# A change to a kernel

A Trainium2 kernel in raw Bass. Each change is traced through the code before it is run; then its result is given, and at the end why.

## The inputs

The reference program's inputs, by name, type and shape:

~~~text
x: float32 [4, 512, 512]
ctx_2048: float32 [4, 1024, 512]
L0_xattn_Wq: float32 [512, 512]
L0_xattn_Wg: float32 [512, 512]
L0_xattn_bg: float32 [512]
L0_xattn_Wkv: float32 [1024, 512]
L0_xattn_Wo: float32 [512, 512]
L0_ffn_Wr: float32 [512, 8]
L0_ffn_We: float32 [8, 512, 512]
L0_ffn_be: float32 [8, 512]
~~~

## The kernel

This version passes the check below. Parts that the changes do not touch are left out, as marked.

~~~python
from contextlib import ExitStack
import concourse.bass as bass
from concourse import mybir
F32 = mybir.dt.float32
F32R = mybir.dt.float32r
BF16 = mybir.dt.bfloat16
U32 = mybir.dt.uint32
I32 = mybir.dt.int32
ALU = mybir.AluOpType
ACT = mybir.ActivationFunctionType
AX_X = mybir.AxisListType.X
P = 128
HEADS = 16
ATTN_EPS = 1e-6
NORM_EPS = 1e-5
def xattn_moe_kernel(nc, x, ctx_in, wq_t, wg_t, bg, wkv_t, wo_t, wr, we, be, out):
    B, L, D = x.shape
    S = ctx_in.shape[1]
    E = we.shape[0]
    KT = D // P
    ST = S // P
    TT = L // P
    G = D // P
    HG = HEADS // G
    HD = D // HEADS
    CW = P + HG
    HC = HD + 1
    assert L == D == 512 and ST == 8 and TT == KT == 4 and E == 8
    W = D + 2 * E
    GATES, TOKEN, PADDED = D, D + E, D + E + 1
    ROWS = B * L + P
    PAIRS = 2 * B * L
    M0 = (2 * (B - 1) * L - E * (P - 1) + P - 1) // P
    M_ALL = PAIRS // P + E - 1
    M1 = M_ALL - M0
    STEPS = B * L // P
    assert M0 == 17 and M_ALL == 39
    XS, YS = 4, 4
    xs_dram = nc.dram_tensor("xs", [E * ROWS + YS * P, W], F32, kind="Internal").ap()
    wx_dram = nc.dram_tensor("we_halves", [E, P, 2 * KT * D], F32, kind="Internal").ap()
    out_rows = out.rearrange("b l d -> (b l) d")
    with ExitStack() as stack:
        def sb(name, shape, dt=F32):
            return stack.enter_context(nc.sbuf_tensor(name, shape, dt))
        def sem(name):
            return stack.enter_context(nc.semaphore(name))
        R = sb("R", [P, 2 * E, KT, D], F32R)
        WK, WV, WQ, WG, WO = range(5)
        W_AT = [2, 4, 6, 8, 12]
        def w_hi(n):
            return R[:, W_AT[n], :, :]
        def w_lo(n):
            return R[:, W_AT[n] + 1, :, :]
# ... lines 54 to 65 left out
        BUF = 4 * D + G * 2 * CW + 2 * D
# ... lines 67 to 72 left out
        be_all = wraw[:, :, :, :].rearrange("p s t d -> p (s t) d")
        khat = sb("khat", [P, 2, D])
        y_sb = [khat[:, 0, :], khat[:, 1, :], expk[:, 0, :], expk[:, 1, :]]
# ... lines 76 to 88 left out
        before = sb("before", [P, P], BF16)
# ... lines 90 to 131 left out
        xidx = sb("xidx", [P, TT, 2], U32)
        w_sel = sb("w_sel", [P, 2 * YS])
        out_idx = sb("out_idx", [P, 2 * YS], U32)
        used = sb("used", [P, 1 + E])
        shift_e = sb("shift_e", [P, E])
        nt = sb("nt", [P, 1 + E])
        tb = sb("tb", [P, E])
        last_t = sb("last_t", [P, 1])
        tile_t = sb("tile_t", [P, M1])
        tile_e = sb("tile_e", [P, M1])
        tile_b = sb("tile_b", [P, M1])
        tile_expert = sb("tile_expert", [P, M_ALL], I32)
        tile_row = sb("tile_row", [P, M_ALL], I32)
        tile_alone = sb("tile_alone", [P, M_ALL], I32)
        pad_row = sb("pad_row", [P, E], I32)
        tp = [stack.enter_context(nc.psum_tensor(f"tp{i}", [P, KT, P], F32)) for i in range(2)]
        pj = [stack.enter_context(nc.psum_tensor(f"pj{i}", [P, D], F32)) for i in range(4)]
        kvb = [stack.enter_context(nc.psum_tensor(f"kvb{i}", [P, D], F32)) for i in range(2)]
        marks = gate[:, :, :].rearrange("p t d -> p (t d)").bitcast(BF16)[:, 0:2 * E * P].rearrange("p (t e c) -> p t e c", t=2, e=E)
        late_z = [a[:, :].rearrange("p (k c) -> p k c", k=KT) for a in kvb]
        kvp = kvb[0][:, 0:G * HC].rearrange("p (g c) -> p g c", g=G)
        w_loaded = [sem(f"w_loaded{i}") for i in range(2 * 4 + 3)]
        ctx_first = sem("ctx_first")
        small_loaded, x_loaded, be_loaded = sem("small_loaded"), sem("x_loaded"), sem("be_loaded")
        ctx_loaded = [sem(f"ctx_loaded{i}") for i in range(2)]
        x2_stored = sem("x2_stored")
        scattered = [sem(f"scattered{i}") for i in range(TT)]
        padded, ends_known = sem("padded"), sem("ends_known")
        xs_loaded = [sem(f"xs_loaded{i}") for i in range(XS)]
        added = [sem(f"added{i}") for i in range(YS)]
        paid, y_scaled = sem("paid"), sem("y_scaled")
        kept, pads_marked, pads_found = sem("kept"), sem("pads_marked"), sem("pads_found")
        e_loaded = [sem(f"e_loaded{i}") for i in range(2)]
        wx_low, wx_stored = sem("wx_low"), sem("wx_stored")
        consts, zeroed = sem("consts"), sem("zeroed")
        N_CONSTS = 11 + 2 + 2 * TT + 2
        w_high, w_low = sem("w_high"), sem("w_low")
        e_high, we_ready = sem("e_high"), sem("we_ready")
        first_loaded = [sem(f"first_loaded{k}") for k in range(KT)]
        first_high, first_low = sem("first_high"), sem("first_low")
        planned = sem("planned")
        dve_step, pool_step = sem("dve_step"), sem("pool_step")
        dve_passed, pool_passed = sem("dve_passed"), sem("pool_passed")
        PER = {
            "t_c": ST, "h_c": ST, "l_c": ST, "t_x": TT, "h_x": TT, "l_x": TT, "t_a": TT, "h_a": TT, "l_a": TT,
            "t_z": TT, "h_z": TT, "k": ST, "v": ST, "kv": ST, "q": G, "g": TT, "at": TT, "wo": TT,
            "logit": TT, "prefix": TT, "expk": ST, "khat": ST, "v_copied": ST, "kvbd": 1,
            "expq": G, "qhat": G, "biased": TT, "gate": TT, "mean_x": 1, "scale_x": 1, "xn": TT, "ag": TT,
            "x2": TT, "mean_x2": TT, "scale_x2": TT, "x2n": TT, "logit_copied": TT, "gap": TT, "egap": TT, "picked": TT,
            "ranked": TT, "slot": TT,
        }
        SEMS = {name: sem(name) for name in PER}
        def nth(name, b, i):
            return (b + 1) * PER[name] + i + 1
        MOE = {name: sem(name) for name in ("t_m", "h_m", "l_m", "m_done", "y_copied")}
        def mth(m):
            return m + 3
        KEYS = []
# ... lines 190 to 200 left out
        QUERIES = [("Q", "", g) for g in range(G)]
# ... lines 202 to 204 left out
        TP_USES, PJ_USES = [], []
# ... lines 206 to 212 left out
        TP_USES = TP_USES[-1:] + TP_USES[:-1]
        assert TP_USES[0] == ("l_c", 0, 0) and len(TP_USES) % 2 == 0 and len(PJ_USES) % 4 == 0
        def place(uses, name, i, second=0):
            return [use[:2] for use in uses].index((name, i)) + second
        def tp_bank(name, i):
            return tp[place(TP_USES, name, i) % 2]
        def halves(kind, i):
            if kind == "x":
                return xT_hi[:, :, i * P:(i + 1) * P], xT_lo[:, :, i * P:(i + 1) * P]
            hi, lo = (ctxT_hi, ctxT_lo) if kind == "c" else (agT_hi, agT_lo)
            return hi[:, i % 2, :, :], lo[:, i % 2, :, :]
        def pj_bank(name, i, second=0):
            return pj[place(PJ_USES, name, i, second) % 4]
        CHUNKS = {}
# ... lines 227 to 230 left out
        def chunk_loaded(u):
            return w_loaded[u if u < 2 * KT else 2 * KT + u // KT - 2]
        def tiles(m):
            return [("T", "m", m + 1), ("M", "", m)]
        START = tiles(0) + [("T", "z", 0), ("T", "z", 1)] + tiles(1) + [("L", "", 0), ("T", "z", 2)] + tiles(2)
# ... lines 236 to 242 left out
        def _(sp):
            srcs = [wkv_t[:, 0:D], wkv_t[:, D:2 * D], wq_t, wg_t, wo_t]
            def load_w_chunks(n):
                for k in range(KT):
                    sp.dma_start(w_raw[n][:, k, :], srcs[n][k * P:(k + 1) * P, :]).then_inc(chunk_loaded(KT * n + k), 16)
            def load_w(n):
                sp.dma_start(w_raw[n], srcs[n].rearrange("(k p) d -> p k d", p=P)).then_inc(chunk_loaded(KT * n), 16)
            def ctx_pair(b, j):
                sp.wait_ge(SEMS["t_c"], nth("t_c", b, 2 * j - 3))
                sp.dma_start(ctx_raw[:, j % 2, :, :],
                             ctx_in[b, 2 * j * P:(2 * j + 2) * P, :].rearrange("(t p) d -> p t d", p=P)).then_inc(ctx_loaded[j % 2], 16)
            def store_x2(b):
                sp.wait_ge(SEMS["x2"], nth("x2", b, TT - 1))
                sp.dma_start(out_rows[bass.ds(b * L, L), :].rearrange("(t p) d -> p t d", p=P), x2[:, :, :]).then_inc(x2_stored, 16)
            def load_x(b):
                sp.dma_start(x_raw, x[b, :, :].rearrange("(t p) d -> p t d", p=P)).then_inc(x_loaded, 16)
# ... lines 259 to 280 left out
            def load_tile(m):
                row = sp.value_load(tile_row[0:1, m:m + 1], min_val=0, max_val=E * ROWS + (YS - 1) * P)
                if m >= XS:
                    sp.wait_ge(MOE["t_m"], mth(m - XS))
                    sp.wait_ge(paid, m - XS + 1)
                sp.dma_start(xs_raw[:, m % XS, :], xs_dram[bass.ds(row, P), :]).then_inc(xs_loaded[m % XS], 16)
            def load_halves(e):
                sp.wait_ge(wx_stored, 16 * 2 * e)
                sp.wait_ge(we_ready, 16 * e)
                sp.dma_start(R[:, 2 * e:2 * e + 2, :, :].rearrange("p a k d -> p (a k d)").bitcast(F32), wx_dram[e, :, :]).then_inc(we_ready, 16)
# ... lines 291 to 294 left out
            sp.wait_ge(wx_stored, 16 * 2 * (E - 1))
            sp.dma_start(be_all[:, 0:4, :], be[0:4, :].rearrange("(a e) d -> a e d", a=1).broadcast_to((P, 4, D))).then_inc(be_loaded, 16)
            sp.wait_ge(SEMS["q"], nth("q", B - 1, G - 1))
            load_halves(3)
            sp.wait_ge(consts, N_CONSTS)
            sp.dma_start(xs_dram[E * ROWS:E * ROWS + YS * P, D:W].rearrange("(s p) c -> p s c", p=P), spare[:, :, :]).then_inc(padded, 16)
            sp.wait_ge(planned, 1)
            for t in range(TT):
# ... lines 303 to 317 left out
            for m in range(M0 - 3, M0):
                for e in range(3 * (m - M0 + 3), min(3 * (m - M0 + 4), E)):
                    row = sp.value_load(pad_row[0:1, e:e + 1], min_val=0, max_val=E * ROWS - P)
                    sp.dma_start(xs_dram[bass.ds(row, P), :], zeros[:, :]).then_inc(padded, 16)
                load_tile(m)
            for s in range(YS):
                sp.wait_ge(added[s], 16)
            sp.wait_ge(padded, 16 * E + 16)
            sp.wait_ge(planned, 2)
# ... lines 327 to 331 left out
        def _(pool):
# ... lines 333 to 336 left out
            def link(ins):
                n_step[0] += 1
                ins.then_inc(pool_step, 1)
                pool.wait_ge(pool_step, n_step[2] * n_step[1] + n_step[0])
            def passed():
                pool.sem_inc(pool_passed, 1)
# ... lines 343 to 389 left out
            def scatter(b, t):
                pool.wait_ge(SEMS["slot"], nth("slot", b, t))
                passed()
                for j in range(2):
                    nc.gpsimd.indirect_dma_start(out=xs_dram[:, :], out_offset=bass.IndirectOffsetOnAxis(ap=xidx[:, t, j:j + 1], axis=0),
                                                 in_=rows[t], in_offset=None).then_inc(scattered[t], 16)
            def scale(k, t0, n, name, b, i):
                pool.wait_ge(SEMS["mean" + name], nth("mean" + name, b, i))
                passed()
                link(nc.gpsimd.tensor_tensor(rstd[:, k, t0:t0 + n], rstd[:, k, t0:t0 + n], mhalf[:, 0:n], ALU.pow))
                nc.gpsimd.tensor_tensor(shift[:, k, t0:t0 + n], shift[:, k, t0:t0 + n], rstd[:, k, t0:t0 + n],
                                        ALU.mult).then_inc(SEMS["scale" + name], 1)
            def load_expert(e, h):
                pool.dma_start(e_raw[:, 2 * h:2 * h + 2, :],
                               we[e, h * 2 * P:(h + 1) * 2 * P, :].rearrange("(k p) f -> p k f", p=P)).then_inc(e_loaded[h], 16)
            def load_expert_at(e, h):
                pool.dma_start(e_raw[:, 2 * h:2 * h + 2, :],
                               we[bass.ds(e, 1), h * 2 * P:(h + 1) * 2 * P, :].rearrange("a (k p) f -> p (a k) f", p=P)).then_inc(e_loaded[h], 16)
            def load_first(k):
                pool.dma_start(num[:, k % 2, 0:D], we[0, k * P:(k + 1) * P, :]).then_inc(first_loaded[k], 16)
            def cut_first(k):
                pool.wait_ge(first_loaded[k], 16)
                nc.gpsimd.tensor_copy(R[:, 0, k, :], num[:, k % 2, 0:D]).then_inc(first_high, 1)
                pool.wait_ge(first_high, k + 1)
                nc.gpsimd.tensor_tensor(R[:, 1, k, :], num[:, k % 2, 0:D], R[:, 0, k, :].bitcast(F32),
                                        ALU.subtract).then_inc(first_low, 1)
                pool.wait_ge(first_low, k + 1)
# ... lines 417 to 430 left out
            pool.wait_ge(zeroed, 1)
            for s in range(YS):
                pool.dma_start(xs_dram[bass.ds(E * ROWS + s * P, P), 0:D], zeros[:, 0:D]).then_inc(added[s], 16)
            pool.wait_ge(w_low, 2 * KT)
            pool.wait_ge(consts, N_CONSTS)
# ... lines 436 to 441 left out
            pool.sem_inc(we_ready, 16)
            scale(0, 0, TT, "_x", 0, 0)
            pool.wait_ge(w_low, 5 * KT)
            load_expert(1, 0)
# ... lines 446 to 449 left out
            with pool.Fori(0, B - 1) as b:
                n_step[1:] = [per, b]
                load_expert_at(2 * b + 2, 0)
                load_expert_at(2 * b + 2, 1)
                cut_to_dram(2 * b + 2, 0)
                load_expert_at(2 * b + 3, 0)
                cut_to_dram(2 * b + 2, 1)
                load_expert_at(2 * b + 3, 1)
                for t in range(TT):
                    scale(1, t, 1, "_x2", b, t)
                cut_to_dram(2 * b + 3, 0)
                scatter(b, 0)
                scatter(b, 1)
                scale(0, 0, TT, "_x", b + 1, 0)
                scatter(b, 2)
                scatter(b, 3)
                cut_to_dram(2 * b + 3, 1)
                assert n_step[0] == start + per
            n_step[:] = [start + per * (B - 1), 0, 0]
            last = B - 1
            for t in range(TT):
                scale(1, t, 1, "_x2", last, t)
            def add_rows(m):
                slot = m % YS
                if m == 0:
                    pool.wait_ge(x2_stored, 16 * B)
                if m == M0:
                    pool.wait_ge(x2_stored, 16 * B + 16)
                pool.wait_ge(y_scaled, m + 1)
                if m >= 1:
                    alone = pool.value_load(tile_alone[0:1, m:m + 1], min_val=0, max_val=16)
                    for d in range(1, min(m, YS - 1) + 1):
                        pool.wait_ge(added[(m - d) % YS], alone + 16 * ((m - d) // YS + 1))
                passed()
                nc.gpsimd.indirect_dma_start(out=out_rows[:, :], out_offset=bass.IndirectOffsetOnAxis(ap=out_idx[:, m % (2 * YS):m % (2 * YS) + 1], axis=0),
                                             in_=y_sb[slot], in_offset=None, compute_op=ALU.add).then_inc(added[slot], 16)
            for step, kind, i in START:
                if step == "M":
                    if i == M0 + 2:
                        pool.wait_ge(planned, 2)
                    if i >= 2:
                        add_rows(i - 2)
                elif step == "K":
                    scatter(last, i)
            add_rows(M_ALL - 2)
            add_rows(M_ALL - 1)
            for s in range(YS):
                pool.wait_ge(added[s], 16 * ((M_ALL - 1 - s) // YS + 2))
        @block.scalar
        def _(act):
            for name in ("h_c", "h_x", "h_a", "h_z", "expk", "v_copied", "expq", "gate", "xn", "x2n", "egap"):
                act.sem_inc(SEMS[name], PER[name])
            act.sem_inc(MOE["h_m"], 2)
            def high_w(u):
                act.wait_ge(chunk_loaded(u), 16)
                nc.scalar.copy(w_hi(u // KT)[:, u % KT, :], w_raw[u // KT][:, u % KT, :]).then_inc(w_high, 1)
            def high(kind, b, i, src=None):
                if kind == "c":
                    act.wait_ge(SEMS["v"], nth("v", b, i - 2))
                if kind == "a":
                    act.wait_ge(SEMS["wo"], nth("wo", b, i - 2))
                dst = x2T[:, i, :, :] if kind == "z" else halves(kind, i)[0]
                act.wait_ge(SEMS["t_" + kind], nth("t_" + kind, b, i))
                src = src if src is not None else tp_bank("h_z" if kind == "z" else "l_" + kind, i)[:, :, :]
                nc.scalar.copy(dst, src).then_inc(SEMS["h_" + kind], 1)
            LAST = B - 1
            def exp_gap(b, t):
                act.wait_ge(SEMS["gap"], nth("gap", b, t))
                nc.scalar.activation(egap[:, :], gap[:, :], ACT.Exp).then_inc(SEMS["egap"], 1)
            def norm(k, t, name, b, src):
                nc.scalar.activation(xn[t], src, ACT.Identity, bias=shift[:, k, t:t + 1], scale=rstd[:, k, t:t + 1]).then_inc(SEMS[name], 1)
            def norm_x(b, t, before_):
                act.wait_ge(SEMS["scale_x"], nth("scale_x", b, 0))
                if before_ is not None:
                    act.wait_ge(scattered[t], 32 * before_ + 32)
                    act.wait_ge(SEMS["t_z"], nth("t_z", before_, t))
                elif t >= 2:
                    act.wait_ge(first_low, KT)
                norm(0, t, "xn", b, x_raw[:, t, :])
            def norm_x2(b, t):
                act.wait_ge(SEMS["scale_x2"], nth("scale_x2", b, t))
                if t >= 2:
                    act.wait_ge(SEMS["t_a"], nth("t_a", b, t))
                norm(1, t, "x2n", b, x2[:, t, :])
            def keys(b, before_):
                for step, kind, i in KEYS:
                    if before_ is None and (step, i) in CHUNKS and kind in ("", "z"):
                        high_w(CHUNKS[step, i])
                    elif step == "T":
                        high(kind, b if kind != "z" else before_, i)
                    elif step == "P" and kind == "k":
                        act.wait_ge(SEMS["k"], nth("k", b, i))
                        act.wait_ge(SEMS["kv"], nth("kv", b, i - 2))
                        nc.scalar.activation(khat[:, i % 2, :], pj_bank("expk", i)[:, :], ACT.Relu)
                        act.wait_ge(SEMS["khat"], nth("khat", b, i - 2)) if i >= 2 else act.wait_ge(SEMS["qhat"], nth("qhat", b, i - 2))
                        nc.scalar.activation(expk[:, i % 2, :], pj_bank("expk", i)[:, :], ACT.Exp).then_inc(SEMS["expk"], 1)
                    elif step == "P":
                        act.wait_ge(SEMS["v"], nth("v", b, i))
                        act.wait_ge(SEMS["kv"], nth("kv", b, i - 2))
                        nc.scalar.copy(vones[:, i % 2, :, 0:HD], pj_bank("v_copied", i)[:, :].rearrange("p (g c) -> p g c", g=HEADS)).then_inc(SEMS["v_copied"], 1)
                        if i == 0 and before_ is not None:
                            norm_x2(before_, TT - 1)
                        if i in (4, 5):
                            norm_x(b, i - 4, before_)
                        if i == 6:
                            norm_x(b, 2, before_)
                            norm_x(b, 3, before_)
                    elif step == "L":
                        exp_gap(before_, i)
            def queries(b):
                for step, kind, i in QUERIES:
                    if step == "T" and kind == "c":
                        if b is LAST:
                            high_m(0, 0)
                        else:
                            high("c", b + 1, 0)
                    elif step == "T":
                        high(kind, b, i)
                    elif step == "Q":
                        act.wait_ge(SEMS["q"], nth("q", b, i))
                        nc.scalar.activation(qhat[:, i, :], pj_bank("expq", i)[:, :], ACT.Relu)
                        act.wait_ge(SEMS["qhat"], nth("qhat", b, i - 2)) if i >= 2 else act.wait_ge(SEMS["khat"], nth("khat", b, ST + i - 2))
                        nc.scalar.activation(expq[:, i % 2, :], pj_bank("expq", i)[:, :], ACT.Exp).then_inc(SEMS["expq"], 1)
                    elif step == "G":
                        act.wait_ge(SEMS["biased"], nth("biased", b, i))
                        nc.scalar.activation(gate[:, i, :], gate[:, i, :], ACT.Tanh, scale=0.5).then_inc(SEMS["gate"], 1)
                    elif step == "O" and i >= 1:
                        if b is LAST:
                            bias_in(i - 1)
                        norm_x2(b, i - 1)
            def bias_in(t):
                act.wait_ge(SEMS["x2"], nth("x2", LAST, t))
                act.dma_start(be_all[:, 4 + t:5 + t, :], be[4 + t:5 + t, :].rearrange("(a e) d -> a e d", a=1).broadcast_to((P, 1, D))).then_inc(be_loaded, 16)
            def high_m(m, slot):
                act.wait_ge(MOE["t_m"], mth(m))
                if m == 0:
                    act.wait_ge(wx_stored, 16 * 2 * (E - 1))
                act.wait_ge(MOE["m_done"], mth(m - 2))
                nc.scalar.copy(xsT_hi[:, slot, :, :], tp[slot][:, :, :]).then_inc(MOE["h_m"], 1)
            act.wait_ge(zeroed, 1)
            nc.scalar.activation(egap[:, :], zeros[:, 0:1], ACT.Exp)
            high_w(0)
            high("c", 0, 0)
            for u in range(1, 2 * KT):
                high_w(u)
            keys(0, None)
            with act.Fori(0, B - 1) as b:
                queries(b)
                keys(b + 1, b)
            queries(B - 1)
            def scale_y(m):
                act.wait_ge(MOE["y_copied"], mth(m))
                nc.scalar.activation(y_sb[m % YS], y_sb[m % YS], ACT.Identity, scale=w_sel[:, m % (2 * YS):m % (2 * YS) + 1]).then_inc(y_scaled, 1)
            for step, kind, i in START:
                if step == "T" and kind == "m":
                    high_m(i, i % 2)
                elif step == "T":
                    high("z", LAST, i, late_z[i % 2])
                    if i == 0:
                        bias_in(TT - 1)
                        norm_x2(LAST, TT - 1)
                elif step == "M":
                    if i >= 1:
                        scale_y(i - 1)
                elif step == "L":
                    exp_gap(LAST, i)
            scale_y(M_ALL - 1)
        @block.vector
        def _(dve):
            for name in ("l_c", "l_x", "l_a", "khat", "kvbd", "qhat", "biased", "mean_x", "ag", "x2", "mean_x2",
                         "logit_copied", "ranked", "gap", "picked", "slot"):
                dve.sem_inc(SEMS[name], PER[name])
            for name in ("l_m", "y_copied"):
                dve.sem_inc(MOE[name], 2)
            n_step = [0, 0, 0]
            def link(ins):
                n_step[0] += 1
                ins.then_inc(dve_step, 1)
                dve.wait_ge(dve_step, n_step[2] * n_step[1] + n_step[0])
            def passed():
                dve.sem_inc(dve_passed, 1)
            def low_w(u):
                dve.wait_ge(w_high, u + 1)
                nc.vector.tensor_tensor(w_lo(u // KT)[:, u % KT, :], w_raw[u // KT][:, u % KT, :], w_hi(u // KT)[:, u % KT, :].bitcast(F32),
                                        ALU.subtract).then_inc(w_low, 1)
            LAST = B - 1
            def low(kind, b, i):
                hi, lo = halves(kind, i)
                dve.wait_ge(SEMS["h_" + kind], nth("h_" + kind, b, i))
                nc.vector.tensor_tensor(lo, tp_bank("l_" + kind, i)[:, :, :], hi.bitcast(F32), ALU.subtract).then_inc(SEMS["l_" + kind], 1)
            def low_m(m, slot):
                dve.wait_ge(MOE["h_m"], mth(m))
                nc.vector.tensor_tensor(xsT_lo[:, slot, :, :], tp[slot][:, :, :], xsT_hi[:, slot, :, :].bitcast(F32), ALU.subtract).then_inc(MOE["l_m"], 1)
            def stats_x(b, t):
                if t == 0:
                    dve.wait_ge(x_loaded, b * 16 + 16)
                link(nc.vector.bn_stats(stats[:, :], x_raw[:, t, :]))
                passed()
                agg = nc.vector.bn_aggr(mv[:, 0, t, :], stats[:, :])
                link(agg)
                if t == TT - 1:
                    centre(0, 0, TT, "mean_x")
            def centre(k, t0, n, name):
                nc.vector.tensor_scalar(shift[:, k, t0:t0 + n], mv[:, k, t0:t0 + n, 0], -1.0, None, ALU.mult)
                nc.vector.tensor_scalar(rstd[:, k, t0:t0 + n], mv[:, k, t0:t0 + n, 1], NORM_EPS, None, ALU.add).then_inc(SEMS[name], 1)
            def pick_two(b, t, bank):
# ... lines 656 to 673 left out
            def rank_two(b, t, bank):
# ... lines 675 to 680 left out
                link(nc.vector.tensor_reduce(rank_t[:, :], prod[:, :, :], AX_X, ALU.add))
                nc.vector.scalar_tensor_tensor(xidx[:, t, :], idf[:, t, 0:2], float(ROWS), rank_t[:, :], ALU.mult, ALU.add).then_inc(SEMS["slot"], 1)
                dve.wait_ge(SEMS["slot"], nth("slot", b, t))
                if b == 0 and t < 2:
# ... lines 685 to 688 left out
            def keys(b, before_):
                for step, kind, i in KEYS:
                    if before_ is None and (step, i) in CHUNKS and kind in ("", "z"):
                        low_w(CHUNKS[step, i])
                    elif step == "T" and kind != "z":
                        low(kind, b, i)
                    elif step == "P" and kind == "k":
                        dve.wait_ge(SEMS["expk"], nth("expk", b, i))
                        nc.vector.scalar_tensor_tensor(khat[:, i % 2, :], expk[:, i % 2, :], 1.0, khat[:, i % 2, :],
                                                       ALU.min, ALU.add).then_inc(SEMS["khat"], 1)
                    elif step == "P":
                        if i in (2, 3):
                            stats_x(b, 2 * i - 4)
                            stats_x(b, 2 * i - 3)
                    elif step == "L":
                        pick_two(before_, i, pj_bank("logit_copied", i))
                    elif step == "K":
                        rank_two(before_, i, pj_bank("ranked", i))
                dve.wait_ge(SEMS["kv"], nth("kv", b, ST - 1))
                for a, n, c0 in ((0, HD, 0), (HD, 1, P)):
                    own = mask[:, c0:c0 + HG * n].rearrange("p (a c e) -> p a c e", a=1, e=n).broadcast_to((P, G, HG, n))
                    each_head = kvp[:, :, a:a + n].rearrange("p g (c e) -> p g c e", c=1).broadcast_to((P, G, HG, n))
                    last = nc.vector.tensor_tensor(kvbd[:, :, c0:c0 + HG * n].rearrange("p g (c e) -> p g c e", e=n), each_head, own, ALU.mult)
                last.then_inc(SEMS["kvbd"], 1)
            def attend(b, t):
# ... lines 714 to 727 left out
                dve.wait_ge(SEMS["gate"], nth("gate", b, t))
                nc.vector.scalar_tensor_tensor(num[:, t % 2, 0:D], gate[:, t, :], 1.0, num[:, t % 2, 0:D], ALU.add, ALU.mult).then_inc(SEMS["ag"], 1)
            def residual(b, t):
                dve.wait_ge(SEMS["wo"], nth("wo", b, t))
                nc.vector.tensor_tensor(x2[:, t, :], pj_bank("x2", t)[:, :], x_raw[:, t, :], ALU.add).then_inc(SEMS["x2"], 1)
                dve.wait_ge(SEMS["x2"], nth("x2", b, t))
                link(nc.vector.bn_stats(stats[:, :], x2[:, t, :]))
                passed()
                link(nc.vector.bn_aggr(mv[:, 1, t, :], stats[:, :]))
                centre(1, t, 1, "mean_x2")
            def queries(b, planning=()):
                for step, kind, i in QUERIES:
                    if step == "T" and kind == "c":
                        if b is LAST:
                            low_m(0, 0)
                            pay(0)
                        else:
                            low("c", b + 1, 0)
                    elif step == "T":
                        low(kind, b, i)
                    elif step == "Q":
                        dve.wait_ge(SEMS["expq"], nth("expq", b, i))
                        nc.vector.scalar_tensor_tensor(qhat[:, i, :], expq[:, i % 2, :], 1.0, qhat[:, i, :],
                                                       ALU.min, ALU.add).then_inc(SEMS["qhat"], 1)
                        next(planning, None) if b is LAST else None
                    elif step == "G":
                        if i == 0:
                            dve.wait_ge(x2_stored, b * 16 + 16)
                            dve.wait_ge(SEMS["x2n"], nth("x2n", b, -1))
                        dve.wait_ge(SEMS["g"], nth("g", b, i))
                        nc.vector.tensor_tensor(gate[:, i, :], pj_bank("biased", i)[:, :], bias[:, :], ALU.add).then_inc(SEMS["biased"], 1)
                    elif step == "A":
                        attend(b, i)
                    elif step == "O":
                        residual(b, i)
            chosen = {}
            def pay(m):
                e = dve.value_load(tile_expert[0:1, m:m + 1], min_val=0, max_val=E - 1)
                chosen[m] = e
                n = m % (2 * YS)
                row = xs_raw[:, m % XS, :]
                nc.vector.tensor_scalar(w_sel[:, n:n + 1], row[:, bass.ds(e + GATES, 1)], 1.0, None, ALU.mult)
                nc.vector.scalar_tensor_tensor(out_idx[:, n:n + 1], pad_token[:, bass.ds(e, 1)], row[:, PADDED:PADDED + 1], row[:, TOKEN:TOKEN + 1],
                                               ALU.mult, ALU.add).then_inc(paid, 1)
            def over(ap, n):
                return ap.rearrange("p (a e) -> p a e", a=1).broadcast_to((P, n, E))
            def each(ap, n):
                return ap.rearrange("p (a e) -> p a e", e=1).broadcast_to((P, ap.shape[1], n))
            def count_tiles(tmp, k0, n, test):
                cmp_ = tmp[:, 0:E * n].rearrange("p (e t) -> p e t", e=E)
                link(nc.vector.tensor_tensor(cmp_, each(run[:, :], n), steps[:, k0:k0 + n].rearrange("p (a t) -> p a t", a=1).broadcast_to((P, E, n)), test))
                link(nc.vector.tensor_reduce(nt[:, 1:1 + E], cmp_, AX_X, ALU.add))
            def first_tiles(tmp):
                sq = tmp[:, 0:E * E].rearrange("p (e f) -> p e f", e=E)
                link(nc.vector.tensor_tensor(sq, below[:, :, :], over(nt[:, 1:1 + E], E), ALU.mult))
                link(nc.vector.tensor_reduce(tb[:, :], sq, AX_X, ALU.add))
            def tiles_of(tmp, m0, T, place):
                big = tmp[:, 0:T * E].rearrange("p (t e) -> p t e", t=T)
                more = tmp[:, T * E:2 * T * E].rearrange("p (t e) -> p t e", t=T)
                link(nc.vector.tensor_tensor(big, each(place[:, 0:T], E), over(tb[:, :], T), ALU.is_ge))
                link(nc.vector.tensor_reduce(tile_e[:, 0:T], big, AX_X, ALU.add))
                link(nc.vector.tensor_scalar(tile_e[:, 0:T], tile_e[:, 0:T], 1.0, None, ALU.subtract))
                nc.vector.tensor_scalar(tile_expert[:, m0:m0 + T], tile_e[:, 0:T], 0.0, None, ALU.max)
                link(nc.vector.tensor_tensor(more, big, over(nt[:, 0:E], T), ALU.mult))
                link(nc.vector.tensor_reduce(tile_b[:, 0:T], more, AX_X, ALU.add))
                link(nc.vector.tensor_tensor(tile_t[:, 0:T], place[:, 0:T], tile_b[:, 0:T], ALU.subtract))
                return big, more
            def plan_full(tmp):
                count_tiles(tmp, 1, STEPS * (B - 1) // B, ALU.is_ge)
                first_tiles(tmp)
                link(nc.vector.tensor_scalar(used[:, 1:1 + E], tb[:, :], -1.0, float(M0), ALU.mult, ALU.add))
                link(nc.vector.scalar_tensor_tensor(used[:, 1:1 + E], used[:, 1:1 + E], 0.0, nt[:, 1:1 + E], ALU.max, ALU.min))
                yield
                tiles_of(tmp, 0, M0, iota_t)
                nc.vector.tensor_scalar(tile_alone[:, 0:M0], tile_t[:, 0:M0], 0.0, 16.0, ALU.is_equal, ALU.mult)
                yield
                link(nc.vector.tensor_scalar(tile_b[:, 0:M0], tile_e[:, 0:M0], float(ROWS), None, ALU.mult))
                nc.vector.scalar_tensor_tensor(tile_row[:, 0:M0], tile_t[:, 0:M0], float(P), tile_b[:, 0:M0], ALU.mult, ALU.add).then_inc(planned, 1)
                dve.wait_ge(planned, 1)
            def plan_rest(tmp):
                at = 2 * M1 * E
                iota_r, tile_u, tile_o = [tmp[:, at + i * M1:at + i * M1 + M1] for i in range(3)]
                shift_r, crowded = tmp[:, at + 3 * M1:at + 3 * M1 + E], tmp[:, at + 3 * M1 + E:at + 3 * M1 + 2 * E + 1]
                nc.vector.scalar_tensor_tensor(pad_row[:, :], iota8[:, :], float(ROWS), run[:, :], ALU.mult, ALU.add).then_inc(ends_known, 1)
                count_tiles(tmp, 0, STEPS, ALU.is_gt)
                link(nc.vector.tensor_tensor(nt[:, 1:1 + E], nt[:, 1:1 + E], used[:, 1:1 + E], ALU.subtract))
                first_tiles(tmp)
                link(nc.vector.tensor_tensor(last_t[:, :], tb[:, E - 1:E], nt[:, E:E + 1], ALU.add))
                link(nc.vector.tensor_scalar(last_t[:, :], last_t[:, :], 1.0, float(M1), ALU.mult, ALU.subtract))
                link(nc.vector.tensor_scalar(iota_r[:, :], iota_t[:, :], last_t[:, 0:1], None, ALU.add))
                link(nc.vector.tensor_tensor(shift_e[:, :], used[:, 1:1 + E], used[:, 0:E], ALU.subtract))
                link(nc.vector.tensor_tensor(shift_e[:, :], shift_e[:, :], nt[:, 0:E], ALU.subtract))
                link(nc.vector.memset(crowded[:, 0:1], 0.0))
                link(nc.vector.tensor_scalar(crowded[:, 1:1 + E], early_run[:, :], float(P), 16.0, ALU.is_gt, ALU.mult))
                link(nc.vector.tensor_tensor(shift_r[:, :], crowded[:, 1:1 + E], crowded[:, 0:E], ALU.subtract))
                yield
                big, more = tiles_of(tmp, M0, M1, iota_r)
                link(nc.vector.tensor_tensor(more, big, over(shift_r[:, :], M1), ALU.mult))
                link(nc.vector.tensor_reduce(tile_u[:, :], more, AX_X, ALU.add))
                link(nc.vector.tensor_scalar(tile_t[:, :], tile_t[:, :], 0.0, 16.0, ALU.is_equal, ALU.mult))
                link(nc.vector.tensor_tensor(tile_u[:, :], tile_u[:, :], tile_t[:, :], ALU.max))
                link(nc.vector.tensor_scalar(tile_t[:, :], iota_t[:, :], 0.0, 16.0, ALU.is_equal, ALU.mult))
                link(nc.vector.tensor_tensor(tile_alone[:, M0:M_ALL], tile_u[:, :], tile_t[:, :], ALU.max))
                yield
                link(nc.vector.tensor_tensor(more, big, over(shift_e[:, :], M1), ALU.mult))
                link(nc.vector.tensor_reduce(tile_o[:, :], more, AX_X, ALU.add))
                link(nc.vector.tensor_tensor(tile_t[:, :], iota_r[:, :], tile_o[:, :], ALU.add))
                link(nc.vector.tensor_scalar(tile_e[:, :], tile_e[:, :], float(ROWS), None, ALU.mult))
                link(nc.vector.scalar_tensor_tensor(tile_b[:, :], tile_t[:, :], float(P), tile_e[:, :], ALU.mult, ALU.add))
                link(nc.vector.scalar_tensor_tensor(tile_t[:, :], iota_r[:, :], 0.0, free_row[:, :], ALU.is_lt, ALU.mult))
                nc.vector.tensor_tensor(tile_row[:, M0:M_ALL], tile_b[:, :], tile_t[:, :], ALU.max).then_inc(planned, 1)
                dve.wait_ge(planned, 2)
            def mark_pads():
                tokens = token[:, :].rearrange("p (t e) -> p t e", e=1).broadcast_to((P, 2, E))
                link(nc.vector.tensor_scalar(early_run[:, :], early_run[:, :], -1.0, float(2 * P), ALU.mult, ALU.add))
                link(nc.vector.tensor_tensor(member_place[:, :, :], early[:, :, :], over(early_run[:, :], 2), ALU.add))
                link(nc.vector.tensor_tensor(early[:, :, :], tokens, early[:, :, :], ALU.subtract))
                link(nc.vector.tensor_tensor(early[:, :, :], early[:, :, :], member_place[:, :, :], ALU.subtract))
                link(nc.vector.scalar_tensor_tensor(list_place[:, :, :], early_members[:, :, :], 0.0, early[:, :, :], ALU.is_equal, ALU.mult))
                link(nc.vector.tensor_tensor(list_place[:, :, :], list_place[:, :, :], member_place[:, :, :], ALU.add))
                dve.wait_ge(x2_stored, 16 * B + 16)
                yield
                for t in range(2):
                    for e in range(E):
                        last = nc.vector.tensor_scalar(marks[:, t, e, :], place_p[:, :], list_place[:, t, e:e + 1], None, ALU.is_equal)
                    last.then_inc(pads_marked, 1)
                    yield
            def find_pads(bank):
                dve.wait_ge(pads_found, 1)
                link(nc.vector.tensor_copy(list_place[:, 0, :], bank[:, 0:E]))
                nc.vector.tensor_tensor(pad_token[:, :], bank[:, E:2 * E], list_place[:, 0, :], ALU.add).then_inc(pads_found, 1)
                dve.wait_ge(pads_found, 2)
            low_w(0)
            low("c", 0, 0)
            for u in range(1, 2 * KT):
                low_w(u)
            dve.wait_ge(small_loaded, 32)
            dve.wait_ge(consts, N_CONSTS)
            keys(0, None)
            for b in range(B - 1):
                queries(b)
                keys(b + 1, b)
            queries(B - 1, plan_full(khat[:, 0, :]))
            def copy_y(m):
                dve.wait_ge(MOE["m_done"], mth(m))
                if m == 0:
                    dve.wait_ge(be_loaded, 16 * (1 + TT))
                if m >= YS:
                    dve.wait_ge(added[m % YS], 16 * (m // YS + 1))
                nc.vector.tensor_tensor(y_sb[m % YS], pj[m % 2][:, :], be_all[:, bass.ds(chosen[m], 1), :].rearrange("p a d -> p (a d)"), ALU.add).then_inc(MOE["y_copied"], 1)
            planning, marking = plan_rest(bias[:, :]), mark_pads()
            for step, kind, i in START:
                if step == "T" and kind == "m":
                    low_m(i, i % 2)
                    pay(i)
                elif step == "M":
                    copy_y(i)
                    if 9 <= i < 12:
                        next(planning, None)
                    if 12 <= i < 15:
                        next(marking, None)
                elif step == "L":
                    pick_two(LAST, i, pj[2 + i % 2])
                elif step == "K":
                    rank_two(LAST, i, pj[2 + i % 2])
                elif step == "C":
                    find_pads(pj[2])
        @block.tensor
        def _(pe):
            for name in ("t_c", "t_x", "t_a", "t_z", "k", "v", "kv", "q", "g", "at", "wo", "logit", "prefix"):
                pe.sem_inc(SEMS[name], PER[name])
            for name in ("t_m", "m_done"):
                pe.sem_inc(MOE[name], 2)
            pe.wait_ge(pool_step, 3)
            LAST = B - 1
            def free(uses, banks, b, name, i, second=0):
                n = place(uses, name, i, second)
                b = b - uses[n][2]
                was, j, off = uses[n - len(banks)]
                pe.wait_ge(SEMS[was], nth(was, (b if n >= len(banks) else b - 1) + off, j))
                return banks[n % len(banks)]
            def turn(kind, b, i, src, bank=None):
                if bank is None:
                    bank = free(TP_USES, tp, b, "h_z" if kind == "z" else "l_" + kind, i)
                for k in range(KT):
                    last = nc.tensor.transpose(bank[:, k, :], src[:, k * P:(k + 1) * P], ident[:, :])
                last.then_inc(SEMS["t_" + kind], 1)
            def three(bank, s_hi, s_lo, m_hi, m_lo, chunk0=None):
                for k in range(KT):
                    if chunk0 is not None:
                        pe.wait_ge(w_low, chunk0 + k + 1)
                    nc.tensor.matmul(bank[:, :], s_hi(k), m_hi(k), start=(k == 0), stop=False)
                    nc.tensor.matmul(bank[:, :], s_hi(k), m_lo(k), start=False, stop=False)
                    last = nc.tensor.matmul(bank[:, :], s_lo(k), m_hi(k), start=False, stop=(k == KT - 1))
                return last
            def logits_of(b, t, bank):
                pe.wait_ge(SEMS["h_z"], nth("h_z", b, t))
                for k in range(KT):
                    for c in range(0, P, HD):
                        last = nc.tensor.matmul(bank[c:c + HD, 0:E], x2T[:, t, k, c:c + HD], wr_sb[:, k, :], start=(k == 0), stop=(k == KT - 1),
                                                skip_group_check=True, tile_position=(0, c))
                last.then_inc(SEMS["logit"], 1)
            def prefix_of(b, t, bank):
                pe.wait_ge(SEMS["picked"], nth("picked", b, t))
                for e0, counted in ((0, before), (E, ones)):
                    for c in range(0, P, HD):
                        last = nc.tensor.matmul(bank[c:c + HD, e0:e0 + E], counted[:, c:c + HD], members[:, t % 2, :], start=True, stop=True,
                                                skip_group_check=True, tile_position=(0, c))
                last.then_inc(SEMS["prefix"], 1)
            def turn_c(b, i):
                pe.wait_ge(ctx_loaded[(i // 2) % 2], b * 32 + 16 * (i // 4 + 1))
                turn("c", b, i, ctx_raw[:, (i // 2) % 2, i % 2, :])
            def keys(b, before_):
                for step, kind, i in KEYS:
                    if before_ is None and (step, i) in CHUNKS and kind in ("", "z"):
                        continue
                    if step == "T" and kind == "c":
                        turn_c(b, i)
                    elif step == "T" and kind == "x":
                        pe.wait_ge(SEMS["xn"], nth("xn", b, i))
                        turn("x", b, i, xn[i])
                    elif step == "T":
                        pe.wait_ge(SEMS["x2n"], nth("x2n", before_, i))
                        turn("z", before_, i, xn[i])
                    elif step == "P":
                        if kind == "k":
                            pe.wait_ge(SEMS["l_c"], nth("l_c", b, i))
                        w = WK if kind == "k" else WV
                        three(free(PJ_USES, pj, b, "expk" if kind == "k" else "v_copied", i),
                              lambda k: ctxT_hi[:, i % 2, k, :], lambda k: ctxT_lo[:, i % 2, k, :],
                              lambda k: w_hi(w)[:, k, :], lambda k: w_lo(w)[:, k, :],
                              KT * w if before_ is None and i == 0 else None).then_inc(SEMS[kind], 1)
                    elif step == "L":
                        logits_of(before_, i, free(PJ_USES, pj, before_, "logit_copied", i))
                    elif step == "K":
                        prefix_of(before_, i, free(PJ_USES, pj, before_, "ranked", i))
                    elif step == "KV":
                        if before_ is None and i == 0:
                            pe.wait_ge(consts, N_CONSTS)
                        pe.wait_ge(SEMS["khat"], nth("khat", b, i))
                        pe.wait_ge(SEMS["v_copied"], nth("v_copied", b, i))
                        if i == 0:
                            pe.wait_ge(SEMS["kvbd"], nth("kvbd", b, -1))
                        for n in range(HEADS):
                            g, r = n // HG, n % HG
                            last = nc.tensor.matmul(kvp[r * HD:(r + 1) * HD, g, :], khat[:, i % 2, n * HD:(n + 1) * HD], vones[:, i % 2, n, :],
                                                    start=(i == 0 and g == 0), stop=(i == ST - 1), skip_group_check=True, tile_position=(0, r * HD))
                        last.then_inc(SEMS["kv"], 1)
            def turn_m(m):
                pe.wait_ge(xs_loaded[m % XS], 16 * (m // XS) + 16)
                pe.wait_ge(MOE["l_m"], mth(m - 2))
                for k in range(KT):
                    last = nc.tensor.transpose(tp[m % 2][:, k, :], xs_raw[:, m % XS, k * P:(k + 1) * P], ident[:, :])
                last.then_inc(MOE["t_m"], 1)
            def queries(b):
                for step, kind, i in QUERIES:
                    if step == "Q":
                        if i == 0:
                            pe.wait_ge(SEMS["l_x"], nth("l_x", b, TT - 1))
                        three(free(PJ_USES, pj, b, "expq", i), lambda k: w_hi(WQ)[:, k, i * P:(i + 1) * P], lambda k: w_lo(WQ)[:, k, i * P:(i + 1) * P],
                              lambda k: xT_hi[:, k, :], lambda k: xT_lo[:, k, :]).then_inc(SEMS["q"], 1)
                    elif step == "G":
                        three(free(PJ_USES, pj, b, "biased", i), lambda k: xT_hi[:, k, i * P:(i + 1) * P], lambda k: xT_lo[:, k, i * P:(i + 1) * P],
                              lambda k: w_hi(WG)[:, k, :], lambda k: w_lo(WG)[:, k, :]).then_inc(SEMS["g"], 1)
                    elif step == "A":
                        if i == 0:
                            pe.wait_ge(SEMS["kvbd"], nth("kvbd", b, 0))
                            pe.wait_ge(SEMS["qhat"], nth("qhat", b, G - 1))
                        for h in range(2):
                            bank = free(PJ_USES, pj, b, "ag", i, h)
                            for g in range(2 * h, 2 * h + 2):
                                last = nc.tensor.matmul(bank[:, (g % 2) * CW:(g % 2 + 1) * CW], qhat[:, g, i * P:(i + 1) * P], kvbd[:, g, :],
                                                        start=True, stop=True, skip_group_check=True)
                        last.then_inc(SEMS["at"], 1)
                    elif step == "T" and kind == "c":
                        if b is LAST:
                            pe.wait_ge(SEMS["l_a"], nth("l_a", LAST, 2))
                            turn_m(0)
                        else:
                            turn_c(b + 1, 0)
                    elif step == "T":
                        pe.wait_ge(SEMS["ag"], nth("ag", b, i))
                        turn("a", b, i, num[:, i % 2, :])
                    elif step == "O":
                        pe.wait_ge(SEMS["l_a"], nth("l_a", b, i))
                        three(free(PJ_USES, pj, b, "x2", i), lambda k: agT_hi[:, i % 2, k, :], lambda k: agT_lo[:, i % 2, k, :],
                              lambda k: w_hi(WO)[:, k, :], lambda k: w_lo(WO)[:, k, :]).then_inc(SEMS["wo"], 1)
# ... lines 1015 to 1022 left out
            def expert(m, slot):
                e = pe.value_load(tile_expert[0:1, m:m + 1], min_val=0, max_val=E - 1)
                pe.wait_ge(we_ready, 16 * e + 16)
                pe.wait_ge(MOE["l_m"], mth(m))
                pe.wait_ge(MOE["y_copied"], mth(m - 2))
                def part(block_of, k):
                    return R[:, bass.ds(block_of, 1), k, :].rearrange("p a d -> p (a d)")
                three(pj[slot], lambda k: xsT_hi[:, slot, k, :], lambda k: xsT_lo[:, slot, k, :],
                      lambda k: part(2 * e, k), lambda k: part(2 * e + 1, k)).then_inc(MOE["m_done"], 1)
            pe.wait_ge(planned, 1)
            pe.wait_ge(SEMS["x2"], nth("x2", LAST, 1))
# ... lines 1034 to 1059 left out
_INS = ["x", "ctx_2048", "L0_xattn_Wq", "L0_xattn_Wg", "L0_xattn_bg", "L0_xattn_Wkv", "L0_xattn_Wo",
        "L0_ffn_Wr", "L0_ffn_We", "L0_ffn_be"]
_TURNED = {"L0_xattn_Wq", "L0_xattn_Wg", "L0_xattn_Wkv", "L0_xattn_Wo"}
_OUTS = [((4, 512, 512), "float32")]
def kernel(**inputs):
# ... lines 1065 to 1070 left out
    for name in _INS:
        a = _np.ascontiguousarray(_np.asarray(inputs[name]).T if name in _TURNED else inputs[name])
        arrays[f"in_{name}_dram"] = a
        args.append(nc.dram_tensor(f"in_{name}_dram", a.shape, _mybir.dt.from_np(a.dtype), kind="ExternalInput").ap())
    for i, (shape, dtype) in enumerate(_OUTS):
        dt = _mybir.dt.from_np(_np.dtype(dtype))
        args.append(nc.dram_tensor(f"out_{i}_dram", shape, dt, kind="ExternalOutput").ap())
# ... lines 1078 to 1082 left out
~~~

## The check

Each version is built for the chip and then run in the instruction-level simulator with its race detector on. The run must end, and the outputs must be finite and agree with the reference within bounds. A version can fail by a data race, a semaphore race, a deadlock, NaN or inf, wrong values, a read of memory that it has not written, or a refusal by the build. The simulator fills memory that was never written with NaN and refuses most reads of bytes that still belong to an earlier tile. The race detector takes semaphore waits and drains, with what follows from them, as order. Queue order serves between TensorE's matmuls and transposes, except in the row-tile case below; on another engine it does not order a compute instruction's write after an earlier compute instruction's read, whatever the distance. It also counts as data races, when nothing orders them, two engines on one PSUM bank and 32-partition quadrant, reads included; two matmuls from different row tiles of one tiling mode into one bank and quadrant; and two Pool instructions in which different Q7 cores both read or both write the same 16 partitions, the cores being counted from each operand's start partition. A wait on an engine's compute instruction covers its earlier compute instructions. Most reads of SBUF or PSUM bytes last written under another tensor's name are refused, padding included.

## Change 1, to the kernel above

~~~diff
--- before.py
+++ after.py
@@ -159,7 +159,7 @@
         padded, ends_known = sem("padded"), sem("ends_known")
         xs_loaded = [sem(f"xs_loaded{i}") for i in range(XS)]
         added = [sem(f"added{i}") for i in range(YS)]
-        paid, y_scaled = sem("paid"), sem("y_scaled")
+        paid, bias_gated = sem("paid"), sem("bias_gated")
         kept, pads_marked, pads_found = sem("kept"), sem("pads_marked"), sem("pads_found")
         e_loaded = [sem(f"e_loaded{i}") for i in range(2)]
         wx_low, wx_stored = sem("wx_low"), sem("wx_stored")
@@ -475,7 +475,7 @@
                     pool.wait_ge(x2_stored, 16 * B)
                 if m == M0:
                     pool.wait_ge(x2_stored, 16 * B + 16)
-                pool.wait_ge(y_scaled, m + 1)
+                pool.wait_ge(MOE["y_copied"], mth(m))
                 if m >= 1:
                     alone = pool.value_load(tile_alone[0:1, m:m + 1], min_val=0, max_val=16)
                     for d in range(1, min(m, YS - 1) + 1):
@@ -597,23 +597,27 @@
                 queries(b)
                 keys(b + 1, b)
             queries(B - 1)
-            def scale_y(m):
-                act.wait_ge(MOE["y_copied"], mth(m))
-                nc.scalar.activation(y_sb[m % YS], y_sb[m % YS], ACT.Identity, scale=w_sel[:, m % (2 * YS):m % (2 * YS) + 1]).then_inc(y_scaled, 1)
+            def gate_bias(m):
+                e = act.value_load(tile_expert[0:1, m:m + 1], min_val=0, max_val=E - 1)
+                if m == 0:
+                    act.wait_ge(be_loaded, 16 * (1 + TT))
+                act.wait_ge(paid, m + 1)
+                if m >= YS:
+                    act.wait_ge(added[m % YS], 16 * (m // YS + 1))
+                nc.scalar.activation(y_sb[m % YS], be_all[:, bass.ds(e, 1), :].rearrange("p a d -> p (a d)"), ACT.Identity,
+                                     scale=w_sel[:, m % (2 * YS):m % (2 * YS) + 1]).then_inc(bias_gated, 1)
+            bias_in(TT - 1)
             for step, kind, i in START:
                 if step == "T" and kind == "m":
                     high_m(i, i % 2)
                 elif step == "T":
                     high("z", LAST, i, late_z[i % 2])
                     if i == 0:
-                        bias_in(TT - 1)
                         norm_x2(LAST, TT - 1)
                 elif step == "M":
-                    if i >= 1:
-                        scale_y(i - 1)
+                    gate_bias(i)
                 elif step == "L":
                     exp_gap(LAST, i)
-            scale_y(M_ALL - 1)
         @block.vector
         def _(dve):
             for name in ("l_c", "l_x", "l_a", "khat", "kvbd", "qhat", "biased", "mean_x", "ag", "x2", "mean_x2",
@@ -870,11 +874,9 @@
             queries(B - 1, plan_full(khat[:, 0, :]))
             def copy_y(m):
                 dve.wait_ge(MOE["m_done"], mth(m))
-                if m == 0:
-                    dve.wait_ge(be_loaded, 16 * (1 + TT))
-                if m >= YS:
-                    dve.wait_ge(added[m % YS], 16 * (m // YS + 1))
-                nc.vector.tensor_tensor(y_sb[m % YS], pj[m % 2][:, :], be_all[:, bass.ds(chosen[m], 1), :].rearrange("p a d -> p (a d)"), ALU.add).then_inc(MOE["y_copied"], 1)
+                dve.wait_ge(bias_gated, m + 1)
+                nc.vector.scalar_tensor_tensor(y_sb[m % YS], pj[m % 2][:, :], w_sel[:, m % (2 * YS):m % (2 * YS) + 1], y_sb[m % YS],
+                                               ALU.mult, ALU.add).then_inc(MOE["y_copied"], 1)
             planning, marking = plan_rest(bias[:, :]), mark_pads()
             for step, kind, i in START:
                 if step == "T" and kind == "m":
~~~

### Trace

1. The hunks, in order.
 - Semaphores: `y_scaled` is renamed `bias_gated`, so the count stays the same.
 - Pool `add_rows`: waits `MOE["y_copied"]` at `mth(m)` instead of `y_scaled`.
 - ACT: `scale_y` becomes `gate_bias`. It does a `value_load` of `tile_expert`, waits `be_loaded`, `paid` and `added`, reads `be_all` and `w_sel`, and writes `y_sb[m % YS]`. `bias_in(TT - 1)` moves ahead of the START loop. `gate_bias(i)` runs at M i, and the tail call is gone.
 - DVE `copy_y`: drops the `be_loaded` and `added` waits, waits `bias_gated`, and computes `pj * w_sel + y_sb` in place.

2. Pool's new count. DVE starts `y_copied` at 2, so copy_y(0) makes 3 = mth(0) and copy_y(38) makes 41 = mth(38). The writers of `y_sb` are ACT, then DVE after `dve.wait_ge(bias_gated, m + 1)`, so `y_copied` covers both. The DMA also reads `out_idx`, written by pay(m) earlier on DVE. The wait on copy_y covers that.

3. Is ACT's `value_load(tile_expert[0:1, m:m + 1])` ordered after the write? It stands before the `paid` wait, so that wait does not serve.
 - For m=0, ACT has just done high_m(1, 1), because tiles(0) is `("T","m",1), ("M","",0)`. It waited t_m for tile 1 from PE, whose START work follows `pe.wait_ge(planned, 1)`. `planned` reaches 1 after `tiles_of(tmp, 0, M0, iota_t)`, with linked instructions in between. This covers columns 0 to 16.
 - For m=17, the column is written by plan_rest, which takes `planned` to 2 in copy_y(11)'s turn. ACT did high_m(17) in tiles(16). Its t_m needs `xs_loaded[1]` for tile 17. The printed SP loop loads up to tile 16 and then does `sp.wait_ge(planned, 2)`. The loads after it are left out, but `load_tile(17)` reads `tile_row[17]`, which is written by that same planned-2 instruction. The order holds, and later m follow it.

4. Is the bias present?
 - The `be_loaded` total is one SP load of 16 plus four bias_in of 16: t=0..2 at O 1..3 and t=3 before START. That is 80 = 16*(1+TT), the full total, so no partial set of increments can meet the wait.
 - Had bias_in(3) stayed at T z 0, after M 0 in START, ACT would have waited for its own later DMA. The move removes that.
 - Moved earlier, bias_in(3) still waits `SEMS["x2"]` for t=3, the same guard on the bytes it overwrites. The lines that place `wraw` are left out, but no wait between the old and new positions guarded that DMA in particular.
 - Can ACT block there? x2(3) needs wo(3), l_a(3) and h_a(3), all inside QUERIES, which ACT has finished. No cycle arises.

5. First writes of the slots: gate_bias(0) writes khat[:,0], which was plan_full's scratch. `act.wait_ge(paid, 1)` is met by pay(0), which reads tile_expert. Pay(0) stands after low_m(0, 0), which needs tile 0, loaded only after `planned`; plan_full is therefore over. PE's reads of khat ended before DVE's `wait_ge(SEMS["kv"], nth("kv", b, ST - 1))`, which also precedes pay. DVE's reads of expk for the last batch are earlier too. So gate_bias(1), (2) and (3), which write khat[:,1] and expk, are covered by `paid` although they no longer follow m_done.

6. Slot reuse. At m=4, slot 0, ACT waits added[0] >= 32: the zero store's 16 and add_rows(0)'s 16. Add_rows(4) cannot contribute, since it needs y_copied(4), which needs bias_gated 5, which comes after this wait. Add_rows(0) itself waited y_copied, so DVE's access of the slot is over as well. At m=38, slot 2, the wait is 16*10 = 160: the zero store plus tiles 2, 6, …, 34, nine tiles. The count is exact.

7. `w_sel` and `out_idx` have eight columns. Does copy_y now read `w_sel` safely?
 - The write by pay(m) is on the same engine, and the Trainium skill warns in its VectorE page that the pipeline drain does not make a same-engine read-after-write safe. The chain pay(m) → `paid` → ACT → `bias_gated` m+1 → copy_y(m) is a semaphore order. The w_sel write precedes the instruction that carries `paid` and is covered by it.
 - The write by pay(m+8) against DVE's read in copy_y(m): queue order does not count. Before pay(m+8), DVE ran copy_y(m+6), which waited bias_gated m+7. Gate_bias(m+6) waited add_rows(m+2), whose Pool wait was y_copied(m+2). That covers copy_y(m). With m=0: pay(8) follows gate_bias(6), added for tile 2, y_copied(2).
 - ACT's own read of w_sel in gate_bias(m) is covered by the same bias_gated value.
 - The DMA's read of out_idx(m) finished by gate_bias(m+4), which waited added for tile m. The `added` wait removed from DVE is therefore inherited through ACT.

8. Deadlock over START order. ACT at M m needs pay(m), at T m on DVE, and add_rows(m-4), at M m-2 on Pool. DVE at M m needs gate_bias(m) and expert(m). Before gate_bias(m), ACT runs high_m(m+1), which needs t_m(m+1) and m_done(m-1). Turn_m(m+1) needs l_m(m-1), and expert(m-1) needs y_copied(m-3). Each of these edges goes to an earlier position, or to a PE or ACT step that does not depend on copy_y(m). Pool's scatter at K depends on DVE's rank_two at the same K and on earlier L steps of ACT. At m=21 ACT needs add_rows(17), which waits for x2's last store, issued by SP after x2 of the last batch; the store call is left out, but x2 does not depend on M 21. SP's load_tile(m) needs t_m(m-4) and paid m-3, also earlier. No cycle is seen; some PE and SP lines are left out.

9. Operand rules. The new `scalar_tensor_tensor` takes `pj[m % 2]` from PSUM, a [P,1] scalar and `y_sb` from SBUF. That is one PSUM tensor input, which the Trainium skill's PSUM page allows for VectorE. The output equals in1 element for element, and all operands start at partition 0. ACT reads SBUF with a register offset and writes SBUF; the scale pointer is the form the old code used. ACT touches no pj bank, so no new PSUM conflict arises.

10. Values. Before: (pj + be) * w. After: pj * w + be * w, with the same expert e from the same tile_expert cell. Only rounding differs. Rows with weight 0 still add 0.

11. The waits removed with scale_y: ACT no longer waits y_copied. Its other writes keep guards of their own: xsT_hi by m_done(m-2), egap by gap, late_z reads by t_z. None of these leaned on y_copied in the printed lines.

12. Forecast: no fault found. The riskiest new access is ACT's tile_expert read ahead of the `paid` wait, closed by high_m's wait on t_m behind `planned`. Next is the w_sel column's rewrite after DVE's own read, closed by the added wait in gate_bias(m+6). The remaining doubt lies in left-out aliasing and PE/SP order. The version should pass.

Verdict before the run: it passes the check (chance of passing: 87 in 100).

### Result

The version passed the check. It also gave the right result on a Trainium2 chip.

## Why change 1 passed

A near version deadlocked:

~~~text
DeadlockException: Deadlock detected!
simulate(): machine quiescent with 42 timeline(s) still parked — deadlock:
  core 0 I-12412: parked on SemWait { wait: SyncWait { sync_type: semaphore, id: 132, ant_name: Some("paid"), wait_mode: sem_ge_imm, wait_value: Some(3), wait_reg: None }, receive_overhead_ns: 0 }
  core 0 I-1253: parked on SemWait { wait: SyncWait { sync_type: semaphore, id: 204, ant_name: Some("y_copied"), wait_mode: sem_ge_imm, wait_value: Some(3), wait_reg: None }, receive_overhead_ns: 8 }
[cut]
~~~

From that version to this one:

~~~diff
--- before.py
+++ after.py
@@ -607,4 +607,5 @@
                 nc.scalar.activation(y_sb[m % YS], be_all[:, bass.ds(e, 1), :].rearrange("p a d -> p (a d)"), ACT.Identity,
                                      scale=w_sel[:, m % (2 * YS):m % (2 * YS) + 1]).then_inc(bias_gated, 1)
+            bias_in(TT - 1)
             for step, kind, i in START:
                 if step == "T" and kind == "m":
@@ -613,5 +614,4 @@
                     high("z", LAST, i, late_z[i % 2])
                     if i == 0:
-                        bias_in(TT - 1)
                         norm_x2(LAST, TT - 1)
                 elif step == "M":
~~~

The riskiest spot is `gate_bias(0)`, which makes ACT wait `be_loaded` at `16 * (1 + TT)` = 80. SP's load gives 16, and ACT's own `bias_in` calls for t = 0, 1, 2 give 48, for 64 in all. The last 16 come from `bias_in(TT - 1)`, also on ACT. The added line before the START loop issues that DMA ahead of the wait.

In the near version the call stood at `("T","z",0)`. START begins with `tiles(0)`, so `("M","",0)` comes first and ACT waits for an increment that it has yet to issue. DVE then stops in `copy_y(0)` at `dve.wait_ge(bias_gated, m + 1)`, after `pay(0)` and `pay(1)`, so `paid` stays at 2 and `y_copied` at 2. The message shows waits for 3 on both. The first is likely SP's `load_tile(6)`; the second is likely Pool's `add_rows(0)`; `expert(2)` on PE waits for the same count, but START puts `("L","",0)` ahead of it, whose `h_z` wait ACT has not met. ACT's own wait is not among the printed lines.

The original kernel was safe because DVE held the `be_loaded` wait while ACT skipped M 0 under `if i >= 1` and reached `bias_in`. The deciding rule comes from the code: an engine passes a wait in its own stream before it issues what follows.

The trace in hindsight. The forecast was right. Step 4 decided it: it counts 80 and states that a call left at T z 0 would have ACT wait for "its own later DMA", which is the near version's deadlock. Steps 6 and 7 close slot reuse (32 at m = 4, 160 at m = 38) and the rewrite of `w_sel` by `pay(m+8)`. Step 3 for tile 17, step 4 on the placement of `wraw`, and step 8 on PE and SP order rest partly on left-out lines. The run settles these doubts for the checker, and the chip's right result shows no fault there in that run.

To carry over. When a wait moves to another engine, count which of its increments that engine issues itself and check that each is issued ahead of the wait in its own stream.
